# A change to a kernel

A Trainium2 kernel in raw Bass. Each change is traced through the code before it is run; then its result is given, and at the end why.

## The inputs

From the reference program:

~~~python
kernel_name = 'mk_lm_tower_d2_tok_ids256_r4_5f1791'
~~~

The reference program's inputs, by name, type and shape:

~~~text
x: int32 [128, 128]
fside_BS_outcomes: float32 [128, 128]
fside_BS_timestamps: float32 [128, 128]
L0_tok_h_q: float32 [25000, 64]
L0_tok_W_o: float32 [1]
L0_tok_W_dt: float32 [1]
L0_tok_W_proj_w: float32 [64, 66]
L0_tok_W_proj_b: float32 [64]
L0_tok_ln_g: float32 [64]
L0_tok_ln_b: float32 [64]
L0_attn_E: float32 [64, 256]
L0_attn_Dx: float32 [256, 64]
L0_attn_Dy: float32 [256, 64]
L0_ffn_gamma: float32 [64]
L0_ffn_beta: float32 [64]
L0_ffn_Wr: float32 [64, 8]
L0_ffn_br: float32 [8]
L0_ffn_W1: float32 [8, 64, 128]
L0_ffn_b1: float32 [8, 128]
L0_ffn_W2: float32 [8, 128, 64]
L0_ffn_b2: float32 [8, 64]
L1_attn_Wq: float32 [64, 64]
L1_attn_bq: float32 [64]
L1_attn_Wk: float32 [64, 64]
L1_attn_bk: float32 [64]
L1_attn_Wv: float32 [64, 64]
L1_attn_bv: float32 [64]
L1_attn_Wo: float32 [64, 64]
L1_attn_bo: float32 [64]
L1_ffn_Wg: float32 [64, 8]
L1_ffn_bg: float32 [8]
L1_ffn_W1: float32 [8, 64, 256]
L1_ffn_b1: float32 [8, 256]
L1_ffn_W2: float32 [8, 256, 64]
L1_ffn_b2: float32 [8, 64]
~~~

## The kernel

This version passes the check below. Parts that the changes do not touch are left out, as marked.

~~~python
from contextlib import ExitStack
import concourse.bass as bass
from concourse import mybir
ALU = mybir.AluOpType
ACT = mybir.ActivationFunctionType
AX = mybir.AxisListType
F32 = mybir.dt.float32
F32R = mybir.dt.float32r
I32 = mybir.dt.int32
U32 = mybir.dt.uint32
P = 128
G = 4
D = 64
N = 256
NCH = N // P
NE = 8
GT = G * P
EPS = 1e-5
DECAY = 0.97
TINY = 1e-12
LAYERS = 2
class Order:
    def __init__(self, eng, sem):
        self.eng, self.sem, self.n = eng, sem, 0
    def one(self):
        self.n += 1
        return 1
    def restart(self):
        if self.n:
            self.eng.wait_ge(self.sem, self.n)
            self.eng.sem_clear(self.sem)
            self.n = 0
class Weights:
    pass
def tower(nc, a, out):
    B = a["x"].shape[0]
    NG = B // G
    TOK = B * P
    NQ = a["L0_tok_h_q"].shape[0]
    H1 = a["L1_ffn_W1"].shape[2]
    ctx = ExitStack()
    with ctx:
        def sb(name, shape, dt=F32):
            return ctx.enter_context(nc.sbuf_tensor(name, shape, dt))
        def ps(name, shape):
            return ctx.enter_context(nc.psum_tensor(name, shape, F32))
        def sem(name):
            return ctx.enter_context(nc.semaphore(name))
        w = Weights()
        w.h_all = sb("h_all", [P, B, D])
        w.gates = [nc.dram_tensor(f"gates{layer}", (NE, TOK), F32).ap() for layer in range(2)]
# ... lines 52 to 68 left out
        w.f0_wr, w.f0_br = sb("f0_wr", [P, NE]), sb("f0_br", [P, NE])
        C1 = H1 // P
        w.f1_w1_hi, w.f1_w1_lo = sb("f1_w1_hi", [P, NE * H1], F32R), sb("f1_w1_lo", [P, NE * H1], F32R)
        w.f1_w2 = sb("f1_w2", [P, NE, C1, D])
        w.f1_b1 = sb("f1_b1", [P, NE, C1])
# ... lines 74 to 89 left out
def _setup(nc, a, w, B, NQ, stage):
    def sb(name, shape, dt=F32):
        return stage.enter_context(nc.sbuf_tensor(name, shape, dt))
    def sem(name):
        return stage.enter_context(nc.semaphore(name))
    bank = [stage.enter_context(nc.psum_tensor(f"st_bank{i}", [P, 512], F32)) for i in range(7)]
# ... lines 96 to 119 left out
    def row(ap, n):
        return ap.rearrange("(o d) -> o d", o=1).broadcast_to([n, ap.shape[0]])
    def col(ap):
        return ap.rearrange("(d o) -> d o", o=1)
# ... lines 124 to 165 left out
    ALL = 16 * len(loads)
    with nc.Block() as block:
        @block.sync
        def _(sp):
            with nc.allow_non_contiguous_dma(reason="small weights, once"):
                for dst, src in loads[0::2]:
                    sp.dma_start(dst, src).then_inc(loaded, 16)
        @block.gpsimd
        def _(pool):
            own = Order(pool, g_order)
            nc.gpsimd.memset(w.ident[:], 1.0).then_inc(g_order, own.one())
            nc.gpsimd.memset(w.sel_in[:], 1.0).then_inc(g_order, own.one())
            nc.gpsimd.memset(w.sel_out[:], 1.0).then_inc(g_order, own.one())
            nc.gpsimd.memset(w.mhalf[:], -0.5).then_inc(g_order, own.one())
            nc.gpsimd.memset(w.eps[:], EPS).then_inc(g_order, own.one())
            nc.gpsimd.iota(w.iota_e[:], pattern=[[1, NE]], base=0, channel_multiplier=0,
                           allow_small_or_imprecise_dtypes=True).then_inc(g_order, own.one())
            nc.gpsimd.iota(lnmask[:], pattern=[[1, P]], base=-1, channel_multiplier=-1,
                           allow_small_or_imprecise_dtypes=True).then_inc(g_order, own.one())
            nc.gpsimd.memset(slot[:], DECAY).then_inc(g_order, own.one())
            pool.wait_ge(g_order, own.n)
            nc.gpsimd.affine_select(out=w.ident[:], in_=w.ident[:], compare_op=ALU.is_equal, fill=0.0,
                                    base=0, pattern=[[-1, P]], channel_multiplier=1).then_inc(g_order, own.one())
            nc.gpsimd.affine_select(out=w.sel_in[:], in_=w.sel_in[:], compare_op=ALU.is_equal, fill=0.0,
                                    base=0, pattern=[[1, G], [-1, G]], channel_multiplier=0).then_inc(g_order, own.one())
            nc.gpsimd.affine_select(out=w.sel_out[:], in_=w.sel_out[:], compare_op=ALU.is_equal,
                                    fill=0.0, base=0, pattern=[[-1, G], [0, P]], channel_multiplier=1).then_inc(g_order, own.one())
            nc.gpsimd.tensor_scalar(w_full[:], lnmask[:], 0.0, None, ALU.max).then_inc(g_order, own.one())
            pool.wait_ge(g_order, own.n)
            nc.gpsimd.tensor_tensor(slot[:], slot[:], w_full[:], ALU.pow).then_inc(g_order, own.one())
            pool.wait_ge(g_order, own.n)
            nc.gpsimd.affine_select(out=w.decay[:], in_=slot[:], compare_op=ALU.is_ge, fill=0.0,
                                    base=-1, pattern=[[1, P]], channel_multiplier=-1).then_inc(made, 1)
        @block.tensor
        def _(pe):
            pe.wait_ge(loaded, ALL)
            pe.wait_ge(made, 1)
            pe.wait_ge(built, 1)
            idn, idd = w.ident[:], w.ident[0:D, 0:D]
            for k in range(3):
                nc.tensor.transpose(bank[6 if k == 2 else 0][:, k * P:(k + 1) * P], natural[:, k, :], idn)
            for c in range(NCH):
                nc.tensor.transpose(bank[1][:, c * P:(c + 1) * P], dx2[:, c, :], idn)
                nc.tensor.transpose(bank[1][:, (2 + c) * P:(3 + c) * P], dy2[:, c, :], idn)
                nc.tensor.transpose(bank[2][:, c * D:(c + 1) * D], e_n[:, c * P:(c + 1) * P], idd)
            nc.tensor.transpose(bank[2][0:D + 2, P:P + D], wproj_n[:], idd)
            nc.tensor.transpose(bank[3][:, 0:P], wqk2[:], idn)
            nc.tensor.transpose(bank[3][0:D, P:P + D], wo_n[:], idd).then_inc(moved, 1)
            for e in range(NE):
                nc.tensor.matmul(bank[4][:, e:e + 1], w1a[0:D, e * P:(e + 1) * P], beta[0:D, :], start=True, stop=True)
            nc.tensor.matmul(bank[4][:, NE:2 * NE], beta_b[:], wr0[0:D, :], start=True, stop=True).then_inc(moved, 1)
            pe.wait_ge(built, 2)
            nc.tensor.matmul(bank[5][:, 0:D], wvb[:, 0:2 * D], wo_t[:], start=True, stop=True)
            nc.tensor.matmul(bank[5][:, D:2 * D], beta_b[:], wo_t[:], start=True, stop=True).then_inc(moved, 1)
        @block.scalar
        def _(act):
            with nc.allow_non_contiguous_dma(reason="small weights, once"):
                for dst, src in loads[1::2]:
                    act.dma_start(dst, src).then_inc(loaded, 16)
            act.wait_ge(moved, 1)
            own = Order(act, a_order)
            nc.scalar.activation(logt[:], bank[6][:, 2 * P:3 * P], ACT.Abs).then_inc(a_order, own.one())
            act.wait_ge(a_order, own.n)
            nc.scalar.activation(w.feat_all[:, :, 1], logt[:], ACT.Ln, bias=1.0).then_inc(a_order, own.one())
            act.wait_ge(a_order, own.n)
            nc.scalar.activation(logt[:, 0:1], logt[:, 0:1], ACT.Copy).then_inc(made, 1)
        @block.vector
        def _(dve):
            own = Order(dve, order)
            dve.wait_ge(loaded, ALL)
            nc.vector.tensor_copy(beta_b[:], beta[0:D, 0:1].to_broadcast([D, P])).then_inc(order, own.one())
            dve.wait_ge(order, own.n)
            nc.vector.tensor_copy(natural[:, 0, :], idx_raw[:]).then_inc(built, 1)
            nc.vector.tensor_scalar(w.f0_wr[:], wr0[:], gamma[:, 0:1], None, ALU.mult).then_inc(order, own.one())
            nc.vector.tensor_copy(w.f1_w1_hi[:], w1b[:]).then_inc(order, own.one())
            dve.wait_ge(order, own.n)
            nc.vector.tensor_tensor(w.f1_w1_lo[:], w1b[:], w.f1_w1_hi[:].bitcast(F32), ALU.subtract).then_inc(order, own.one())
            dve.wait_ge(moved, 1)
            nc.vector.tensor_scalar(w.idx_all[:], bank[0][:, 0:P], 0.0, float(NQ - 1), ALU.max, ALU.min).then_inc(order, own.one())
            nc.vector.tensor_copy(w.feat_all[:, :, 0], bank[0][:, P:2 * P]).then_inc(order, own.one())
            for src, hi, lo in ((bank[1][:, 0:N], w.dx_hi, w.dx_lo), (bank[1][:, N:2 * N], w.dy_hi, w.dy_lo),
                                (bank[3][:, 0:P], w.wqk_hi, w.wqk_lo)):
                nc.vector.tensor_copy(hi[:], src).then_inc(order, own.one())
                dve.wait_ge(order, own.n)
                nc.vector.tensor_tensor(lo[:], src, hi[:].bitcast(F32), ALU.subtract).then_inc(order, own.one())
            nc.vector.tensor_copy(w.et[:], bank[2][:, 0:P].rearrange("p (c d) -> p c d", c=NCH)).then_inc(order, own.one())
            nc.vector.tensor_copy(w.wproj[0:D + 2, :], bank[2][0:D + 2, P:P + D]).then_inc(order, own.one())
            nc.vector.tensor_copy(w.wv2[:, D:D + 1], bank[3][:, 0:1]).then_inc(order, own.one())
            nc.vector.tensor_copy(w.wv2[:, D + 1:D + 2], bank[3][:, D:D + 1]).then_inc(order, own.one())
            nc.vector.tensor_copy(wo_t[:], bank[3][0:D, P:P + D]).then_inc(order, own.one())
            dve.wait_ge(moved, 2)
            nc.vector.tensor_copy(beta_b[:], scale_b[0:D, 0:1].to_broadcast([D, P])).then_inc(order, own.one())
            dve.wait_ge(order, own.n)
            nc.vector.tensor_copy(w.bv2[:, D:D + 2], bq0[:]).then_inc(built, 1)
            nc.vector.tensor_tensor(w.f0_b1[:, :, 0], bank[4][:, 0:NE], w.f0_b1[:, :, 0], ALU.add).then_inc(order, own.one())
            nc.vector.tensor_tensor(w.f0_br[:], bank[4][:, NE:2 * NE], w.f0_br[:], ALU.add).then_inc(order, own.one())
            nc.vector.tensor_scalar(w1a[:], w1a[:], gamma[:, 0:1], None, ALU.mult).then_inc(order, own.one())
            dve.wait_ge(order, own.n)
            nc.vector.tensor_copy(w.f0_w1_hi[:], w1a[:]).then_inc(order, own.one())
            dve.wait_ge(order, own.n)
            nc.vector.tensor_tensor(w.f0_w1_lo[:], w1a[:], w.f0_w1_hi[:].bitcast(F32), ALU.subtract).then_inc(order, own.one())
            dve.wait_ge(moved, 3)
            nc.vector.tensor_copy(w.wv2[:, 0:D], bank[5][:, 0:D]).then_inc(order, own.one())
            nc.vector.tensor_copy(w.bv2[:, 0:D], bank[5][:, D:2 * D]).then_inc(order, own.one())
            dve.wait_ge(made, 2)
            dve.wait_ge(order, own.n)
            nc.vector.tensor_scalar(w.feat_all[:, :, 0], w.feat_all[:, :, 0], w_feat[:, 0:1], None,
                                    ALU.mult).then_inc(order, own.one())
            nc.vector.tensor_scalar(w.feat_all[:, :, 1], w.feat_all[:, :, 1], w_feat[:, 1:2], None,
                                    ALU.mult).then_inc(order, own.one())
            dve.wait_ge(order, own.n)
            nc.vector.tensor_scalar(w.feat_all[:], w.feat_all[:], -5.0, 5.0, ALU.max, ALU.min).then_inc(order, own.one())
            dve.wait_ge(order, own.n)
K = 8
def turns(eng, steps, NG, own):
    lanes = -(-steps // K)
    first = lanes - 1 + (lanes - 1) % 2
    def iteration(it, odd):
        for slot in range(K):
            for lane in reversed(range(lanes)):
                g = it - lane
                if lane * K + slot < steps and not (isinstance(g, int) and not 0 <= g < NG):
                    yield lane * K + slot, g, (odd + lane) % 2
        own.restart()
    for it in range(first):
        yield from iteration(it, it % 2)
    with eng.Fori(first // 2, NG // 2) as pair:
        for u in range(2):
            yield from iteration(pair * 2 + u, u)
    for it in range(NG, NG + lanes - 1):
        yield from iteration(it, it % 2)
def some(count):
    return not (isinstance(count, int) and count <= 0)
def held(eng, value):
    return value if isinstance(value, int) else eng.snap(value)
def parity_count(g, q, each):
    return each * (g // 2 + 1) if isinstance(g, int) else g * (each // 2) + (each - q * (each // 2))
def wide(ap, n):
    return ap.unsqueeze(2).to_broadcast([ap.shape[0], ap.shape[1], n])
def rows(ap, n):
    return ap.unsqueeze(1).to_broadcast([ap.shape[0], n, ap.shape[1]])
(GATHER, _1, T1, PROJ, Z1, STATS2, E2, D2,
 _8, T2, U, _11, S, _13, R, _15,
 GRAM, _17, A, Z3, D3, T3, _22, Y,
 V, H1, STATS5, V5, Z5, D5, T4, _31,
 GATE, W, WT, F0, _36, F1, _38, F2,
 F2A, F3, F3A, F4, SUM, _45, _46, TF) = range(48)
def _layer0(nc, a, w, NG, stage, out):
    def sb(name, shape, dt=F32):
        return stage.enter_context(nc.sbuf_tensor(name, shape, dt))
    def ps(name, shape):
        return stage.enter_context(nc.psum_tensor(name, shape, F32))
    def sem(name):
        return stage.enter_context(nc.semaphore(name))
    xin = [sb(f"xin{q}", [P, G, D + 4]) for q in range(2)]
    idx_g = sb("idx_g", [P, 2, G], I32)
    xt = sb("xt", [D + 3, GT])
    st = {k: sb(f"st{k}", [P, G, 2]) for k in range(1, 6)}
    bn = {k: sb(f"bn{k}", [P, G, 6]) for k in range(1, 6)}
    ve = {k: sb(f"ve{k}", [P, G]) for k in range(1, 6)}
    rs = {k: sb(f"rs{k}", [P, G]) for k in range(1, 6)}
    nb = {k: sb(f"nb{k}", [P, G]) for k in range(1, 6)}
    z = {k: sb(f"z{k}", [P, G, D]) for k in range(1, 6)}
    vn = {k: sb(f"vn{k}", [P, G]) for k in (2, 5)}
    rn = {k: sb(f"rn{k}", [P, G]) for k in (2, 5)}
    rr5 = sb("rr5", [P, G])
    zg = sb("zg", [P, G, D])
    h0 = sb("h0", [P, G, D])
    h1 = sb("h1", [P, G, D])
    lnv = [sb(f"lnv{q}", [P, G, D]) for q in range(2)]
    split = {k: sb(f"split{k}", [P, G, 2 * D], F32R) for k in (2, 3, 5)}
    et_in = sb("et_in", [P, GT], F32R)
    at_in = sb("at_in", [P, GT], F32R)
    xs = [sb(f"xs{q}", [P, GT], F32R) for q in range(2)]
    u = sb("u", [P, NCH, GT])
    m_c, r_c, s_c = (sb(n, [G, P]) for n in ("m_c", "r_c", "s_c"))
    sig = sb("sig", [G, P + 1])
    ab = sb("ab", [P, GT])
    d_in = sb("d_in", [P, NCH, GT])
    x = [sb(f"x{q}", [P, NCH, GT]) for q in range(2)]
    pm = sb("pm", [P, GT])
    y = sb("y", [P, NCH, GT])
    logits, top = sb("logits", [P, G, NE]), sb("top", [P, G, NE])
    ix, ixf = sb("ix", [P, G, NE], U32), sb("ixf", [P, G, 2])
    gap, th, wt2 = sb("gap", [P, G]), sb("th", [P, G]), sb("wt2", [P, G, 2])
    eq = sb("eq", [P, 2, G, NE])
    gate = sb("gate", [P, G, NE])
    gt = sb("gt", [G * NE, P])
    wb = [sb(f"wb{q}", [P, NE // 2, GT]) for q in range(2)]
    hid = sb("hid", [P, 2, 2, GT])
    part = sb("part", [P, 2, GT])
    acc = [sb(f"acc{q}", [P, GT]) for q in range(2)]
    p_t, p_tm, p_gr = ps("p_t", [P, 512]), ps("p_tm", [P, 2 * G, D]), ps("p_gr", [P, 512])
    p_u, p_h, p_y = ps("p_u", [P, NCH, GT]), ps("p_h", [P, 2, GT]), ps("p_y", [P, GT])
    gathered = [sem(f"gathered{q}") for q in range(2)]
    idx_ready, feat_ready = sem("idx_ready"), sem("feat_ready")
    t1_ready, xt_ready, proj_ready = sem("t1_ready"), sem("xt_ready"), sem("proj_ready")
    stats = {k: sem(f"stats{k}") for k in range(1, 6)}
    rstd = {k: sem(f"rstd{k}") for k in range(1, 6)}
    bias = {k: sem(f"bias{k}") for k in range(1, 6)}
    z_ready = {k: sem(f"z_ready{k}") for k in range(1, 6)}
    vn_ready = {k: sem(f"vn_ready{k}") for k in (2, 5)}
    rn_ready = {k: sem(f"rn_ready{k}") for k in (2, 5)}
    h0_ready, lnv_ready = sem("h0_ready"), sem("lnv_ready")
    split_ready = {k: sem(f"split_ready{k}") for k in (2, 3, 5)}
    t_ready = {k: sem(f"t_ready{k}") for k in (2, 3, 5)}
    in_ready = {k: sem(f"in_ready{k}") for k in (2, 3, 5)}
    u_psum, u_ready = sem("u_psum"), sem("u_ready")
    s_ready, r_ready, r_psum, ab_ready = sem("s_ready"), sem("r_ready"), sem("r_psum"), sem("ab_ready")
    x_ready, gram_ready, pm_ready, a_ready = sem("x_ready"), sem("gram_ready"), sem("pm_ready"), sem("a_ready")
    y_psum, y_ready, v_ready, h1_ready = sem("y_psum"), sem("y_ready"), sem("v_ready"), sem("h1_ready")
    logit_psum, gap_ready, th_ready = sem("logit_psum"), sem("gap_ready"), sem("th_ready")
    gate_ready, gt_psum, gt_stored = sem("gate_ready"), sem("gt_psum"), sem("gt_stored")
    wb_loaded = [sem(f"wb_loaded{q}") for q in range(2)]
    up_psum, hid_ready, down_psum = sem("up_psum"), sem("hid_ready"), sem("down_psum")
    part_ready, acc_ready, tf_ready, h2_ready = sem("part_ready"), sem("acc_ready"), sem("tf_ready"), sem("h2_ready")
    d_own, a_own, p_own, t_own, s_own = sem("d_own"), sem("a_own"), sem("p_own"), sem("t_own"), sem("s_own")
    ones_ready = sem("ones_ready")
    stored = sem("stored")
    NPAIR = NE // 2
    def ahead(g, n):
        return min(g + n, NG) if isinstance(g, int) else g + n
    def seqs(g):
        return w.h_all[:, bass.ds(g * G, G), :]
    with nc.Block() as block:
        @block.gpsimd
        def _(pool):
            own = Order(pool, p_own)
            for q in range(2):
                last = nc.gpsimd.memset(xin[q][:, :, D + 2:D + 4], 1.0)
            last.then_inc(ones_ready, 1)
            def power(k, src):
                nc.gpsimd.tensor_tensor(ve[k][:], src, w.eps[:], ALU.add).then_inc(p_own, own.one())
                pool.wait_ge(p_own, own.n)
            for step, g, q in turns(pool, TF + 1, NG, own):
                if step == GATHER:
                    if some(g - 1):
                        pool.wait_ge(t1_ready, g - 1)
                    nc.gpsimd.tensor_copy(idx_g[:, q, :], w.idx_all[:, bass.ds(g * G, G)]).then_inc(p_own, own.one())
                    nc.gpsimd.tensor_copy(xin[q][:, :, D:D + 2],
                                          w.feat_all[:, bass.ds(g * G, G), :]).then_inc(feat_ready, 1)
                    pool.wait_ge(p_own, own.n)
                    for j in range(G):
                        nc.gpsimd.indirect_dma_start(
                            out=xin[q][:, j, 0:D], out_offset=None, in_=a["L0_tok_h_q"],
                            in_offset=bass.IndirectOffsetOnAxis(ap=idx_g[:, q, j:j + 1], axis=0),
                        ).then_inc(gathered[q], 16)
                if step in (PROJ, STATS2, A, V, STATS5):
                    k = {PROJ: 1, STATS2: 2, A: 3, V: 4, STATS5: 5}[step]
                    pool.wait_ge(stats[k], g + 1)
                    power(k, st[k][:, :, 1])
                    nc.gpsimd.tensor_tensor(rs[k][:], ve[k][:], w.mhalf[:], ALU.pow).then_inc(rstd[k], 1)
                if step == Z1:
                    pool.wait_ge(z_ready[1], g + 1)
                    nc.gpsimd.tensor_tensor(zg[:], z[1][:], rows(w.lng[:], G), ALU.mult).then_inc(p_own, own.one())
                    pool.wait_ge(p_own, own.n)
                    nc.gpsimd.tensor_tensor(h0[:], zg[:], rows(w.lnb[:], G), ALU.add).then_inc(h0_ready, 1)
                if step in (E2, V5):
                    k = {E2: 2, V5: 5}[step]
                    pool.wait_ge(vn_ready[k], g + 1)
                    power(k, vn[k][:])
                    nc.gpsimd.tensor_tensor(rn[k][:], ve[k][:], w.mhalf[:], ALU.pow).then_inc(rn_ready[k], 1)
                if step == T2:
                    pool.wait_ge(z_ready[2], g + 1)
                    pool.wait_ge(rn_ready[2], g + 1)
                    nc.gpsimd.tensor_tensor(lnv[q][:], z[2][:], wide(rn[2][:], D), ALU.mult).then_inc(lnv_ready, 1)
                if step in (F2A, F3A, SUM):
                    p = {F2A: 1, F3A: 2, SUM: 3}[step]
                    pool.wait_ge(part_ready, g * NPAIR + (p + 1))
                    if p > 1:
                        pool.wait_ge(acc_ready, g * (NPAIR - 1) + (p - 1))
                    nc.gpsimd.tensor_tensor(acc[q][:], acc[q][:], part[:, p % 2, :], ALU.add).then_inc(acc_ready, 1)
        @block.tensor
        def _(pe):
            own = Order(pe, t_own)
            def transposes(src, width):
                for j in range(G):
                    last = nc.tensor.transpose(p_t[0:width, j * P:(j + 1) * P], src(j), w.ident[:])
                return last
            def stacked(dst, hi, lo, moving):
                nc.tensor.matmul(dst, hi, moving, start=True, stop=False)
                return nc.tensor.matmul(dst, lo, moving, start=False, stop=True)
            def down(g, p):
                pe.wait_ge(hid_ready, g * NE + (2 * p + 2))
                if some(g * NPAIR + p):
                    pe.wait_ge(part_ready, g * NPAIR + p)
                for half in range(2):
                    last = nc.tensor.matmul(p_y[half * D:half * D + D, :], w.f0_w2[:, 2 * p + half, 0, :],
                                            hid[:, p % 2, half, :], start=True, stop=True)
                last.then_inc(down_psum, 1)
            pe.wait_ge(ones_ready, 1)
            for step, g, q in turns(pe, TF + 1, NG, own):
                if step == T1:
                    pe.wait_ge(gathered[q], parity_count(g, q, 16 * G))
                    pe.wait_ge(feat_ready, g + 1)
                    transposes(lambda j: xin[q][:, j, 0:D + 3], D + 3).then_inc(t1_ready, 1)
                if step == PROJ:
                    pe.wait_ge(xt_ready, g + 1)
                    for j in range(G):
                        last = nc.tensor.matmul(p_tm[:, j, :], xt[:, j * P:(j + 1) * P], w.wproj[:],
                                                start=True, stop=True)
                    last.then_inc(proj_ready, 1)
                if step in (T2, T3, T4):
                    k = {T2: 2, T3: 3, T4: 5}[step]
                    pe.wait_ge(split_ready[k], g + 1)
                    if step == T4:
                        pe.wait_ge(in_ready[3], ahead(g, 2))
                    transposes(lambda j: split[k][:, j, :].bitcast(F32), P).then_inc(t_ready[k], 1)
                if step == U:
                    pe.wait_ge(in_ready[2], g + 1)
                    for c in range(NCH):
                        cols = slice(c * P, (c + 1) * P)
                        last = stacked(p_u[:, c, :], w.dx_hi[:, cols], w.dx_lo[:, cols], et_in[:])
                    last.then_inc(u_psum, 1)
                if step == S:
                    pe.wait_ge(u_ready, g + 1)
                    for j in range(G):
                        for c in range(NCH):
                            last = nc.tensor.matmul(p_u[0:G, 0, 0:P], w.sel_in[:, j, :], u[:, c, j * P:(j + 1) * P],
                                                    start=(j + c == 0), stop=(j == G - 1 and c == NCH - 1))
                    last.then_inc(s_ready, 1)
                if step == R:
                    pe.wait_ge(r_ready, g + 1)
                    for j in range(G):
                        last = nc.tensor.matmul(p_gr[:, j * P:(j + 1) * P], w.sel_out[:, j, :], r_c[:],
                                                start=True, stop=True)
                    last.then_inc(r_psum, 1)
                if step == GRAM:
                    pe.wait_ge(x_ready, g + 1)
                    for j in range(G):
                        tile = slice(j * P, (j + 1) * P)
                        for c in range(NCH):
                            last = nc.tensor.matmul(p_gr[:, tile], x[q][:, c, tile], x[q][:, c, tile],
                                                    start=(c == 0), stop=(c == NCH - 1))
                    last.then_inc(gram_ready, 1)
                if step == A:
                    pe.wait_ge(pm_ready, g + 1)
                    pe.wait_ge(lnv_ready, g + 1)
                    for j in range(G):
                        last = nc.tensor.matmul(p_gr[:, j * D:(j + 1) * D], pm[:, j * P:(j + 1) * P], lnv[q][:, j, :],
                                                start=True, stop=True)
                    last.then_inc(a_ready, 1)
                if step == Y:
                    pe.wait_ge(in_ready[3], g + 1)
                    for c in range(NCH):
                        cols = slice(c * P, (c + 1) * P)
                        last = stacked(p_u[:, c, :], w.dy_hi[:, cols], w.dy_lo[:, cols], at_in[:])
                    last.then_inc(y_psum, 1)
                if step == V:
                    pe.wait_ge(y_ready, g + 1)
                    for j in range(G):
                        for c in range(NCH):
                            last = nc.tensor.matmul(p_tm[:, j, :], y[:, c, j * P:(j + 1) * P], w.et[:, c, :],
                                                    start=(c == 0), stop=(c == NCH - 1))
                    last.then_inc(v_ready, 1)
                if step == GATE:
                    pe.wait_ge(in_ready[5], g + 1)
                    pe.wait_ge(y_ready, ahead(g, 2))
                    for j in range(G):
                        last = nc.tensor.matmul(p_u[:, 0, j * NE:(j + 1) * NE],
                                                xs[q][:, j * P:(j + 1) * P].bitcast(F32), w.f0_wr[:],
                                                start=True, stop=True)
                    last.then_inc(logit_psum, 1)
                if step == WT:
                    pe.wait_ge(gate_ready, g + 1)
                    pe.wait_ge(z_ready[4], ahead(g, 2))
                    nc.tensor.transpose(p_tm[0:G * NE, 0:2, :].rearrange("p a d -> p (a d)"), gate[:].rearrange("p g e -> p (g e)"),
                                        w.ident[:]).then_inc(gt_psum, 1)
                if step in (F0, F1, F2, F3, F4):
                    p = (F0, F1, F2, F3, F4).index(step)
                    if p:
                        down(g, p - 1)
                    if p < NPAIR:
                        for half in range(2):
                            cols = slice((2 * p + half) * P, (2 * p + half + 1) * P)
                            last = stacked(p_h[:, half, :], w.f0_w1_hi[:, cols], w.f0_w1_lo[:, cols], xs[q][:])
                            last.then_inc(up_psum, 1)
                if step == TF:
                    pe.wait_ge(acc_ready, g * (NPAIR - 1) + (NPAIR - 1))
                    pe.wait_ge(in_ready[5], ahead(g, 3))
                    transposes(lambda j: acc[q][:, j * P:(j + 1) * P], P).then_inc(tf_ready, 1)
        @block.scalar
        def _(act):
            own = Order(act, a_own)
            def normalise(k, src, scale, offset):
                for j in range(G):
                    last = nc.scalar.activation(z[k][:, j, :], src(j), ACT.Identity, scale=scale[:, j:j + 1],
                                                bias=offset[:, j:j + 1])
                last.then_inc(z_ready[k], 1)
            nc.scalar.activation(th[:], w.eps[:], ACT.Gelu).then_inc(a_own, own.one())
            act.wait_ge(a_own, own.n)
            for step, g, q in turns(act, TF + 1, NG, own):
                if step == T1:
                    act.wait_ge(t1_ready, g + 1)
                    nc.scalar.activation(xt[:], p_t[0:D + 3, :], ACT.Identity).then_inc(xt_ready, 1)
                if step == Z1:
                    act.wait_ge(bias[1], g + 1)
                    normalise(1, lambda j: p_tm[:, j, :], rs[1], nb[1])
                if step == E2:
                    act.wait_ge(bias[2], g + 1)
                    normalise(2, lambda j: h0[:, j, :], rs[2], nb[2])
                    nc.scalar.activation(seqs(g), h0[:], ACT.Identity).then_inc(a_own, own.one())
                if step == Z3:
                    act.wait_ge(bias[3], g + 1)
                    normalise(3, lambda j: p_gr[:, j * D:(j + 1) * D], rs[3], nb[3])
                if step == H1:
                    act.wait_ge(bias[4], g + 1)
                    normalise(4, lambda j: p_tm[:, j, :], rs[4], nb[4])
                if step == Z5:
                    act.wait_ge(bias[5], g + 1)
                    normalise(5, lambda j: h1[:, j, :], rr5, nb[5])
                if step in (T2, T3, T4):
                    k, dst = {T2: (2, et_in), T3: (3, at_in), T4: (5, xs[q])}[step]
                    act.wait_ge(t_ready[k], g + 1)
                    nc.scalar.activation(dst[:], p_t[:], ACT.Identity).then_inc(in_ready[k], 1)
                if step == U:
                    act.wait_ge(u_psum, g + 1)
                    nc.scalar.activation(u[:], p_u[:], ACT.Relu).then_inc(u_ready, 1)
                if step == R:
                    act.wait_ge(r_psum, g + 1)
                    nc.scalar.activation(ab[:], p_gr[:], ACT.Copy, scale=DECAY).then_inc(ab_ready, 1)
                if step == GATE:
                    act.wait_ge(gap_ready, g + 1)
                    nc.scalar.activation(th[:], gap[:], ACT.Tanh, scale=0.5).then_inc(th_ready, 1)
                if step == WT:
                    act.wait_ge(gt_psum, g + 1)
                    if some(g * 16):
                        act.wait_ge(gt_stored, g * 16)
                    nc.scalar.activation(gt[:], p_tm[0:G * NE, 0:2, :].rearrange("p a d -> p (a d)"), ACT.Identity).then_inc(a_own, own.one())
                    if some((g - 1) * NPAIR):
                        act.wait_ge(part_ready, (g - 1) * NPAIR)
                    act.wait_ge(a_own, own.n)
                    act.dma_start(w.gates[0][:, bass.ds(g * GT, GT)].rearrange("e (j t) -> j e t", j=G),
                                  gt[:]).then_inc(gt_stored, 16)
                if step in (F0, F1, F2, F3):
                    p = (F0, F1, F2, F3, F4).index(step)
                    for half in range(2):
                        e = 2 * p + half
                        act.wait_ge(up_psum, g * NE + (e + 1))
                        nc.scalar.activation(hid[:, p % 2, half, :], p_h[:, half, :], ACT.Gelu,
                                             bias=w.f0_b1[:, e, 0:1]).then_inc(hid_ready, 1)
        @block.vector
        def _(dve):
            own = Order(dve, d_own)
            def moments(k, src):
                for j in range(G):
                    last = nc.vector.bn_stats(bn[k][:, j, :], src(j))
                last.then_inc(d_own, own.one())
                dve.wait_ge(d_own, own.n)
                for j in range(G):
                    last = nc.vector.bn_aggr(st[k][:, j, :], bn[k][:, j, :])
                last.then_inc(stats[k], 1)
            def offset(k, scale):
                nc.vector.scalar_tensor_tensor(nb[k][:], st[k][:, :, 0], -1.0, scale[:], ALU.mult,
                                               ALU.mult).then_inc(bias[k], 1)
            def normal_variance(k):
                nc.vector.tensor_tensor(vn[k][:], rs[k][:], rs[k][:], ALU.mult).then_inc(d_own, own.one())
                dve.wait_ge(d_own, own.n)
                nc.vector.tensor_tensor(vn[k][:], vn[k][:], st[k][:, :, 1], ALU.mult).then_inc(vn_ready[k], 1)
            def parts(k):
                nc.vector.tensor_copy(split[k][:, :, 0:D], z[k][:]).then_inc(d_own, own.one())
                dve.wait_ge(d_own, own.n)
                nc.vector.tensor_tensor(split[k][:, :, D:2 * D], z[k][:], split[k][:, :, 0:D].bitcast(F32),
                                        ALU.subtract).then_inc(split_ready[k], 1)
            nc.vector.memset(sig[:, 0:1], 0.0).then_inc(d_own, own.one())
            dve.wait_ge(d_own, own.n)
            for step, g, q in turns(dve, TF + 1, NG, own):
                if step == PROJ:
                    dve.wait_ge(proj_ready, g + 1)
                    moments(1, lambda j: p_tm[:, j, :])
                if step == STATS2:
                    dve.wait_ge(h0_ready, g + 1)
                    moments(2, lambda j: h0[:, j, :])
                if step == A:
                    dve.wait_ge(a_ready, g + 1)
                    moments(3, lambda j: p_gr[:, j * D:(j + 1) * D])
                if step == V:
                    dve.wait_ge(v_ready, g + 1)
                    moments(4, lambda j: p_tm[:, j, :])
                if step == STATS5:
                    dve.wait_ge(h1_ready, g + 1)
                    moments(5, lambda j: h1[:, j, :])
                if step in (Z1, E2, Z3, H1):
                    k = {Z1: 1, E2: 2, Z3: 3, H1: 4}[step]
                    dve.wait_ge(rstd[k], g + 1)
                    offset(k, rs[k])
                if step == E2:
                    normal_variance(2)
                if step == V5:
                    dve.wait_ge(rstd[5], g + 1)
                    normal_variance(5)
                if step == Z5:
                    dve.wait_ge(rn_ready[5], g + 1)
                    nc.vector.tensor_tensor(rr5[:], rs[5][:], rn[5][:], ALU.mult).then_inc(d_own, own.one())
                    dve.wait_ge(d_own, own.n)
                    offset(5, rr5)
                if step in (D2, D3, D5):
                    k = {D2: 2, D3: 3, D5: 5}[step]
                    dve.wait_ge(z_ready[k], g + 1)
                    parts(k)
                if step == S:
                    dve.wait_ge(s_ready, g + 1)
                    nc.vector.tensor_copy(s_c[:], p_u[0:G, 0, 0:P]).then_inc(d_own, own.one())
                    dve.wait_ge(d_own, own.n)
                    nc.vector.tensor_tensor_scan(m_c[:], s_c[:], s_c[:], 0.0, ALU.max, ALU.max).then_inc(d_own, own.one())
# ... lines 671 to 694 left out
                if step == Y:
                    dve.wait_ge(y_psum, g + 1)
                    nc.vector.scalar_tensor_tensor(y[:], p_u[:], 0.0, x[q][:], ALU.max, ALU.mult).then_inc(y_ready, 1)
                if step == H1:
                    dve.wait_ge(z_ready[4], g + 1)
                    nc.vector.tensor_tensor(h1[:], seqs(g), z[4][:], ALU.add).then_inc(h1_ready, 1)
                    nc.vector.tensor_tensor(seqs(g), seqs(g), z[4][:], ALU.add).then_inc(d_own, own.one())
                if step == GATE:
                    dve.wait_ge(logit_psum, g + 1)
                    nc.vector.tensor_tensor(logits[:], p_u[:, 0, 0:G * NE].rearrange("p (j e) -> p j e", j=G),
                                            rows(w.f0_br[:], G), ALU.add).then_inc(d_own, own.one())
                    dve.wait_ge(d_own, own.n)
# ... lines 707 to 711 left out
                if step == W:
# ... lines 713 to 728 left out
                    dve.wait_ge(d_own, own.n)
                    nc.vector.tensor_tensor(gate[:], eq[:, 0, :, :], eq[:, 1, :, :], ALU.add).then_inc(gate_ready, 1)
                if step in (F1, F2, F3, F4):
                    p = (F1, F2, F3, F4).index(step)
                    dve.wait_ge(down_psum, g * NPAIR + (p + 1))
                    if p == 0:
                        dve.wait_ge(wb_loaded[q], parity_count(g, q, 32))
                        if some(g - 1):
                            dve.wait_ge(tf_ready, g - 1)
                    elif p == 1:
                        if some(g * (NPAIR - 1)):
                            dve.wait_ge(acc_ready, g * (NPAIR - 1))
                    elif p == NPAIR - 1:
                        if some(g * (NPAIR - 1) + (p - 2)):
                            dve.wait_ge(acc_ready, g * (NPAIR - 1) + (p - 2))
                    dst = part[:, p % 2, :] if p else acc[q][:]
                    nc.vector.scalar_tensor_tensor(dst, p_y[:], w.f0_b2[:, p:p + 1], wb[q][:, p, :], ALU.add,
                                                   ALU.mult).then_inc(part_ready, 1)
                if step == TF:
                    dve.wait_ge(tf_ready, g + 1)
                    halves = p_t[:].rearrange("p (j two d) -> p two j d", j=G, two=2)
                    nc.vector.tensor_tensor(seqs(g), seqs(g), halves[:, 0], ALU.add).then_inc(d_own, own.one())
                    dve.wait_ge(d_own, own.n)
                    nc.vector.tensor_tensor(seqs(g), seqs(g), halves[:, 1], ALU.add).then_inc(h2_ready, 1)
        @block.sync
        def _(sp):
            own = Order(sp, s_own)
            for step, g, q in turns(sp, TF + 1, NG, own):
                if step == WT:
                    cols = bass.ds(held(sp, g * GT), GT)
                    sp.wait_ge(gt_stored, g * 16 + 16)
                    for half in range(2):
                        src = w.gates[0].rearrange("(p two) t -> two p t", two=2)[half][:, cols]
                        sp.dma_start(wb[q][half * D:half * D + D, :, :],
                                     src.unsqueeze(0).to_broadcast([D, NPAIR, GT])).then_inc(wb_loaded[q], 16)
            if out is not None:
                sp.wait_ge(h2_ready, NG)
                sp.dma_start(out.rearrange("b t d -> t b d"), w.h_all[:]).then_inc(stored, 16)
                sp.wait_ge(stored, 16)
# ... lines 768 to 772 left out
def _layer1(nc, a, w, NG, stage, out):
    def sb(name, shape, dt=F32):
        return stage.enter_context(nc.sbuf_tensor("l1_" + name, shape, dt))
    def ps(name, shape):
        return stage.enter_context(nc.psum_tensor("l1_" + name, shape, F32))
    def sem(name):
        return stage.enter_context(nc.semaphore("l1_" + name))
# ... lines 780 to 800 left out
    eq = sb("eq", [P, 2, G, NE])
    gate = sb("gate", [P, G, NE])
    gt = sb("gt", [G * NE, P])
    wb = [sb(f"wb{q}", [P, NE // 2, GT]) for q in range(2)]
    hid = sb("hid", [P, 4, 2, GT])
    part = sb("part", [P, 2, GT])
    acc = [sb(f"acc{q}", [P, GT]) for q in range(2)]
    p_t, p_sc, p_gr = ps("p_t", [P, 512]), ps("p_sc", [P, 512]), ps("p_gr", [P, 512])
# ... lines 809 to 811 left out
    bias = {k: sem(f"bias{k}") for k in range(2)}
    z_ready = {k: sem(f"z_ready{k}") for k in range(2)}
    split_ready = {k: sem(f"split_ready{k}") for k in range(2)}
    t_ready = {k: sem(f"t_ready{k}") for k in range(2)}
    in_ready = {k: sem(f"in_ready{k}") for k in range(2)}
    qk_psum, v_psum, q_ready, k_ready, v_ready = (sem(n) for n in ("qk_psum", "v_psum", "q_ready", "k_ready", "v_ready"))
    score_psum, top_ready, prob_ready, pt_psum, pt_ready = (
# ... lines 819 to 824 left out
    part_ready, acc_ready, tf_ready, h4_ready = sem("part_ready"), sem("acc_ready"), sem("tf_ready"), sem("h4_ready")
    d_own, a_own, p_own, t_own, s_own = sem("d_own"), sem("a_own"), sem("p_own"), sem("t_own"), sem("s_own")
    stored = sem("stored")
    NPAIR = NE // 2
    CH = w.f1_w2.shape[2]
    NST = NPAIR * CH
    assert M_FLAST == M_F0 + NST + 1
    H1 = CH * P
    def seqs(g):
        return w.h_all[:, bass.ds(g * G, G), :]
    def ahead(g, n):
        return min(g + n, NG) if isinstance(g, int) else g + n
    with nc.Block() as block:
        @block.gpsimd
        def _(pool):
            own = Order(pool, p_own)
            for step, g, q in turns(pool, M_TF + 1, NG, own):
                if step in (L_STATS, M_STATS):
                    k = (L_STATS, M_STATS).index(step)
                    pool.wait_ge(stats[k], g + 1)
                    nc.gpsimd.tensor_tensor(ve[k][:], st[k][:, :, 1], w.eps[:], ALU.add).then_inc(p_own, own.one())
                    pool.wait_ge(p_own, own.n)
                    nc.gpsimd.tensor_tensor(rs[k][:], ve[k][:], w.mhalf[:], ALU.pow).then_inc(rstd[k], 1)
                if step == L_T:
                    pool.wait_ge(z_ready[0], g + 1)
                    nc.gpsimd.tensor_tensor(seqs(g), seqs(g), rows(w.bo[:], G), ALU.add).then_inc(hb_ready, 1)
                if M_F0 < step <= M_SUM and (step - M_F0 - 2) % CH == 0:
                    p = (step - M_F0 - 2) // CH - 1
                    if p > 0:
                        pool.wait_ge(part_ready, g * NPAIR + (p + 1))
                        nc.gpsimd.tensor_tensor(acc[q][:], acc[q][:], part[:, p % 2, :], ALU.add).then_inc(acc_ready, 1)
                        if p < NPAIR - 1:
                            if some(g * (NPAIR - 1) + p):
                                pool.wait_ge(acc_ready, g * (NPAIR - 1) + p)
        @block.tensor
        def _(pe):
            own = Order(pe, t_own)
            def transposes(src):
                for j in range(G):
                    last = nc.tensor.transpose(p_t[:, j * P:(j + 1) * P], src(j), w.ident[:])
                return last
            def stacked(dst, hi, lo, moving):
                nc.tensor.matmul(dst, hi, moving, start=True, stop=False)
                return nc.tensor.matmul(dst, lo, moving, start=False, stop=True)
            for step, g, q in turns(pe, M_TF + 1, NG, own):
                if step in (L_T, M_T):
                    k = (L_T, M_T).index(step)
                    pe.wait_ge(split_ready[k], g + 1)
                    if k:
                        pe.wait_ge(in_ready[0], ahead(g, 2))
                    transposes(lambda j: split[k][:, j, :].bitcast(F32)).then_inc(t_ready[k], 1)
                if step == L_QKV:
                    pe.wait_ge(in_ready[0], g + 1)
                    stacked(p_sc[:], w.wqk_hi[:], w.wqk_lo[:], xa[:]).then_inc(qk_psum, 1)
                    for j in range(G):
# ... lines 880 to 899 left out
                if step == M_GATE:
                    pe.wait_ge(in_ready[1], g + 1)
                    pe.wait_ge(v_ready, ahead(g, 2))
                    for j in range(G):
                        last = nc.tensor.matmul(p_gr[:, j * NE:(j + 1) * NE],
# ... lines 905 to 907 left out
                if step == M_WT:
                    pe.wait_ge(gate_ready, g + 1)
                    nc.tensor.transpose(p_gr[0:G * NE, 0:P], gate[:].rearrange("p g e -> p (g e)"),
                                        w.ident[:]).then_inc(gt_psum, 1)
                if M_F0 <= step <= M_FLAST:
                    s = step - M_F0
                    if s >= 2:
                        p, c = divmod(s - 2, CH)
                        pe.wait_ge(hid_ready, g * NST + (s - 1))
                        if c == 0:
                            if some(g * NPAIR + p):
                                pe.wait_ge(part_ready, g * NPAIR + p)
                        for half in range(2):
# ... lines 921 to 924 left out
                    if s < NST:
                        p, c = divmod(s, CH)
                        for half in range(2):
                            at = (2 * p + half) * H1 + c * P
                            last = stacked(p_h[:, s % 2, half, :], w.f1_w1_hi[:, at:at + P], w.f1_w1_lo[:, at:at + P],
                                           xs[q][:])
                            last.then_inc(up_psum, 1)
                if step == M_TF:
                    pe.wait_ge(acc_ready, g * (NPAIR - 1) + (NPAIR - 1))
                    pe.wait_ge(pt_ready, ahead(g, M_TF // K))
                    transposes(lambda j: acc[q][:, j * P:(j + 1) * P]).then_inc(tf_ready, 1)
        @block.scalar
        def _(act):
            own = Order(act, a_own)
            for step, g, q in turns(act, M_TF + 1, NG, own):
                if step in (L_Z, M_Z):
                    k = (L_Z, M_Z).index(step)
                    act.wait_ge(bias[k], g + 1)
                    offset = nb[k]
                    if step == L_Z:
                        offset = offset0
                        nc.scalar.activation(offset0[:], nb[0][:], ACT.Identity).then_inc(a_own, own.one())
                        act.wait_ge(a_own, own.n)
                    for j in range(G):
                        src = h3[:, j, :] if k else w.h_all[:, bass.ds(g * G + j, 1), :]
                        last = nc.scalar.activation(z[k][:, j, :], src, ACT.Identity, scale=rs[k][:, j:j + 1],
                                                    bias=offset[:, j:j + 1])
                    last.then_inc(z_ready[k], 1)
                if step in (L_T, M_T):
                    k, dst = ((0, xa), (1, xs[q]))[step == M_T]
                    act.wait_ge(t_ready[k], g + 1)
                    nc.scalar.activation(dst[:], p_t[:], ACT.Identity).then_inc(in_ready[k], 1)
                if step == L_QKV:
                    act.wait_ge(qk_psum, g + 1)
                    nc.scalar.activation(qt[:], p_sc[0:D, :], ACT.Identity, bias=w.bqk[0:D, :]).then_inc(q_ready, 1)
                if step == L_EXP:
                    act.wait_ge(top_ready, g + 1)
                    for j in range(G):
                        tile = slice(j * P, (j + 1) * P)
                        last = nc.scalar.activation(prob[:, tile], p_sc[:, tile], ACT.Exp, bias=nmax[:, j:j + 1],
                                                    scale=float(D) ** -0.5, accum_out=total[:, j:j + 1])
                    last.then_inc(prob_ready, 1)
                if step == L_PT:
                    act.wait_ge(pt_psum, g + 1)
                    nc.scalar.activation(pt[:], p_t[:], ACT.Identity).then_inc(pt_ready, 1)
                if step == M_GATE:
                    act.wait_ge(gap_ready, g + 1)
                    nc.scalar.activation(th[:], gap[:], ACT.Tanh, scale=0.5).then_inc(th_ready, 1)
                if step == M_WT:
                    act.wait_ge(gt_psum, g + 1)
                    if some(g * 16):
                        act.wait_ge(gt_stored, g * 16)
                    nc.scalar.activation(gt[:], p_gr[0:G * NE, 0:P], ACT.Identity).then_inc(a_own, own.one())
                    if some((g - 1) * NPAIR):
                        act.wait_ge(part_ready, (g - 1) * NPAIR)
                    act.wait_ge(a_own, own.n)
                    act.dma_start(w.gates[1][:, bass.ds(g * GT, GT)].rearrange("e (j t) -> j e t", j=G),
                                  gt[:]).then_inc(gt_stored, 16)
                if M_F0 <= step < M_F0 + NST:
                    s = step - M_F0
                    p, c = divmod(s, CH)
                    for half in range(2):
                        act.wait_ge(up_psum, g * (2 * NST) + (2 * s + half + 1))
                        last = nc.scalar.activation(hid[:, s % 4, half, :], p_h[:, s % 2, half, :], ACT.Gelu,
                                                    bias=w.f1_b1[:, 2 * p + half, c:c + 1])
                        if half:
                            last.then_inc(hid_ready, 1)
        @block.vector
        def _(dve):
            own = Order(dve, d_own)
            for step, g, q in turns(dve, M_TF + 1, NG, own):
# ... lines 996 to 1012 left out
                if step in (L_D, M_D):
                    k = (L_D, M_D).index(step)
                    dve.wait_ge(z_ready[k], g + 1)
                    nc.vector.tensor_copy(split[k][:, :, 0:D], z[k][:]).then_inc(d_own, own.one())
                    dve.wait_ge(d_own, own.n)
# ... lines 1018 to 1058 left out
                if step == M_W:
# ... lines 1060 to 1075 left out
                    dve.wait_ge(d_own, own.n)
                    nc.vector.tensor_tensor(gate[:], eq[:, 0, :, :], eq[:, 1, :, :], ALU.add).then_inc(gate_ready, 1)
                if M_F0 + CH < step <= M_FLAST and (step - M_F0 - 1) % CH == 0:
                    p = (step - M_F0 - 1) // CH - 1
                    dve.wait_ge(down_psum, g * NPAIR + (p + 1))
                    if p == 0:
                        dve.wait_ge(wb_loaded[q], parity_count(g, q, 32))
                        if some(g - 1):
                            dve.wait_ge(tf_ready, g - 1)
                    elif p == 1:
                        if some(g * (NPAIR - 1)):
                            dve.wait_ge(acc_ready, g * (NPAIR - 1))
                    elif p == NPAIR - 1:
                        if some(g * (NPAIR - 1) + (p - 2)):
                            dve.wait_ge(acc_ready, g * (NPAIR - 1) + (p - 2))
                    dst = part[:, p % 2, :] if p else acc[q][:]
# ... lines 1092 to 1100 left out
        def _(sp):
            own = Order(sp, s_own)
            for step, g, q in turns(sp, M_TF + 1, NG, own):
                if step == M_WT:
                    cols = bass.ds(held(sp, g * GT), GT)
                    sp.wait_ge(gt_stored, g * 16 + 16)
                    for half in range(2):
                        src = w.gates[1].rearrange("(p two) t -> two p t", two=2)[half][:, cols]
                        sp.dma_start(wb[q][half * D:half * D + D, :, :],
                                     src.unsqueeze(0).to_broadcast([D, NPAIR, GT])).then_inc(wb_loaded[q], 16)
                if step == M_TF:
                    sp.wait_ge(h4_ready, g + 1)
                    sp.dma_start(out[bass.ds(g * G, G), :, :].rearrange("b t d -> t b d"), seqs(g)).then_inc(stored, 16)
            sp.wait_ge(stored, 16 * NG)
def kernel(**inputs):
# ... lines 1116 to 1121 left out
    for name, value in inputs.items():
        value = _np.ascontiguousarray(value)
        arrays[f"in_{name}"] = value
        aps[name] = nc.dram_tensor(f"in_{name}", value.shape, _mybir.dt.from_np(value.dtype), kind="ExternalInput").ap()
    shape = (*inputs["x"].shape, inputs["L0_tok_h_q"].shape[1])
    out = nc.dram_tensor("out", shape, _mybir.dt.float32, kind="ExternalOutput").ap()
# ... lines 1128 to 1130 left out
~~~

## The check

Each version is built for the chip and then run in the instruction-level simulator with its race detector on. The run must end, and the outputs must be finite and agree with the reference within bounds. A version can fail by a data race, a semaphore race, a deadlock, NaN or inf, wrong values, a read of memory that it has not written, or a refusal by the build. The simulator fills memory that was never written with NaN and refuses most reads of bytes that still belong to an earlier tile.

## Change 1, to the kernel above

~~~diff
--- before.py
+++ after.py
@@ -307,9 +307,9 @@
 (GATHER, _1, T1, PROJ, Z1, STATS2, E2, D2,
  _8, T2, U, _11, S, _13, R, _15,
  GRAM, _17, A, Z3, D3, T3, _22, Y,
- V, H1, STATS5, V5, Z5, D5, T4, _31,
- GATE, W, WT, F0, _36, F1, _38, F2,
- F2A, F3, F3A, F4, SUM, _45, _46, TF) = range(48)
+ V, H1, STATS5, V5, Z5, D5, _30, T4,
+ GATE, W, _34, WT, F0, F1, _38, F2,
+ F2A, F3, F3A, F4, SUM, _45, TF) = range(47)
 def _layer0(nc, a, w, NG, stage, out):
     def sb(name, shape, dt=F32):
         return stage.enter_context(nc.sbuf_tensor(name, shape, dt))
@@ -469,7 +469,8 @@
                     k = {T2: 2, T3: 3, T4: 5}[step]
                     pe.wait_ge(split_ready[k], g + 1)
                     if step == T4:
-                        pe.wait_ge(in_ready[3], ahead(g, 2))
+                        if some(g - 1):
+                            pe.wait_ge(h2_ready, g - 1)
                     transposes(lambda j: split[k][:, j, :].bitcast(F32), P).then_inc(t_ready[k], 1)
                 if step == U:
                     pe.wait_ge(in_ready[2], g + 1)
@@ -528,8 +529,8 @@
                     last.then_inc(logit_psum, 1)
                 if step == WT:
                     pe.wait_ge(gate_ready, g + 1)
-                    pe.wait_ge(z_ready[4], ahead(g, 2))
-                    nc.tensor.transpose(p_tm[0:G * NE, 0:2, :].rearrange("p a d -> p (a d)"), gate[:].rearrange("p g e -> p (g e)"),
+                    pe.wait_ge(u_ready, ahead(g, 4))
+                    nc.tensor.transpose(p_u[0:G * NE, 1, 0:P], gate[:].rearrange("p g e -> p (g e)"),
                                         w.ident[:]).then_inc(gt_psum, 1)
                 if step in (F0, F1, F2, F3, F4):
                     p = (F0, F1, F2, F3, F4).index(step)
@@ -542,7 +543,7 @@
                             last.then_inc(up_psum, 1)
                 if step == TF:
                     pe.wait_ge(acc_ready, g * (NPAIR - 1) + (NPAIR - 1))
-                    pe.wait_ge(in_ready[5], ahead(g, 3))
+                    pe.wait_ge(in_ready[3], ahead(g, 4))
                     transposes(lambda j: acc[q][:, j * P:(j + 1) * P], P).then_inc(tf_ready, 1)
         @block.scalar
         def _(act):
@@ -591,7 +592,7 @@
                     act.wait_ge(gt_psum, g + 1)
                     if some(g * 16):
                         act.wait_ge(gt_stored, g * 16)
-                    nc.scalar.activation(gt[:], p_tm[0:G * NE, 0:2, :].rearrange("p a d -> p (a d)"), ACT.Identity).then_inc(a_own, own.one())
+                    nc.scalar.activation(gt[:], p_u[0:G * NE, 1, 0:P], ACT.Identity).then_inc(a_own, own.one())
                     if some((g - 1) * NPAIR):
                         act.wait_ge(part_ready, (g - 1) * NPAIR)
                     act.wait_ge(a_own, own.n)
~~~

### Trace

1. The hunks in order.
 - Step table: T4 moves 30→31, WT 34→35, F0 35→36, TF 47→46, and the range becomes 47.
 - PE T4: the wait on `in_ready[3]` is replaced by a wait on `h2_ready`, only if `some(g - 1)`. It concerns bank `p_t`.
 - PE WT: the destination moves from `p_tm` to `p_u[0:32, 1, 0:128]`, and the wait from `z_ready[4]` to `u_ready` at g+4.
 - PE TF: the wait moves from `in_ready[5]` g+3 to `in_ready[3]` g+4. It concerns `p_t`.
 - ACT WT: the source of `gt` becomes the same `p_u` slice.

2. Schedule. The names count 0 to 46, and `lanes` = ceil(47/8) = 6, as before. `first` = 5 + 1 = 6, so iterations 0 to 5 have integer g. Within a slot the lanes run from 5 down to 0, with g = it − lane.
 - Slot 0: F2A, GATE, V, GRAM, GATHER.
 - Slot 1: F3, W, H1, T2.
 - Slot 2: F3A, STATS5, A, U, T1.
 - Slot 3: F4, WT, V5, Z3, PROJ.
 - Slot 4: SUM, F0, Z5, D3, S, Z1.
 - Slot 5: F1, D5, T3, STATS2.
 - Slot 6: TF, R, E2.
 - Slot 7: F2, T4, Y, D2.

3. WT's new operands. `p_u` is [P, 2, 512] fp32, so index 1 is its second 2 KiB bank. The transpose writes 32 partitions by 128 fp32 columns from a 128×32 fp32 input, and ACT reads the same shape into `gt` [32, 128]. PE writing PSUM and ACT reading it are legal.

4. Is bank 1 of `p_u` free at WT? At it=10, WT has g=6 and waits `u_ready` ≥ 10. U(9), issued at slot 2, is counted as 10 by ACT's Relu, so its read is over. Y(7) of iteration 9 was read by DVE, and GATE(6) waits `y_ready` ≥ 8, which is Y(7). The next writer of the bank is Y(8) at slot 7. It waits `in_ready[3]` ≥ 9, raised by ACT's T3 copy at slot 5, behind ACT's WT read at slot 3. The Trainium skill's PSUM page calls ScalarE's queue strict FIFO. In the tail the clamp to NG asks only for increments that exist. Closed.

5. The removed `z_ready[4]` wait: does PROJ still find `p_tm` free? V(it−3) writes `p_tm` at slot 0, and DVE's moments and ACT's H1 normalise read it. PROJ(it) at slot 3 waits `pe.wait_ge(xt_ready, g + 1)`. ACT raises that at slot 2, after its H1 at slot 1, which itself waits on `bias[4]`, downstream of DVE's moments. The readers are covered.

6. WT's `gate_ready` wait used to come before U within slot 2. It now comes at slot 3, after U. Could U(it−1) overwrite the logits in `p_u` bank 0 while DVE's GATE(it−4) reads them? PE's A(it−2) stands ahead of U in slot 2 and waits `pm_ready`. That increment answers `gram_ready`, sent by PE's GRAM at slot 0. The DVE lines that raise `pm_ready` are left out, but they must follow that GRAM and are expected in DVE's GRAM step, lane 2, after its GATE, lane 4. Likely covered, and not needed for the finding.

7. TF on `p_t`. The PE write order in an iteration is now T2, T1, T3, TF, T4. At it=10, TF has g=5 and waits `in_ready[3]` ≥ 9; the preceding writer T3(8) is counted as 9. In the tail, at it=NG+3, TF(NG−2) follows T4(NG−1), and GATE(NG−1) has waited `in_ready[5]` ≥ NG. At it=NG+4, TF(NG−1) waits for the final `acc_ready`. That depends on DVE's F4 part, issued after DVE's TF(NG−2) reads. No gap there.

8. T2 and T1 on `p_t`. T2(it−1) follows T4(it−4) of the previous iteration. GATE(it−4) at slot 0 waits `in_ready[5]` ≥ it−3, exactly that copy. U waits `in_ready[2]` before T1, and PROJ waits `xt_ready` before T3. All three hold.

9. T4 in the steady state. At it=10, T4 has g=7; the preceding `p_t` writer is TF(5), whose reader DVE raises `h2_ready` to 6. The new wait is `h2_ready` ≥ g−1 = 6, which is right. At it=5, g=2 waits for 1, and TF(0) exists. No cycle appears: DVE's TF at slot 6 needs only `tf_ready`, and PE issued TF before T4.

10. What protects T4 in the first trips? At it=3, T4 has g=0. TF would have g=−2 and is skipped by `turns`, so the preceding writer of `p_t` is T3(1) at slot 5. Its reader is ACT's `nc.scalar.activation(dst[:], p_t[:], ACT.Identity)`, which raises `in_ready[3]` to 2. The old wait at T4(0) was exactly `in_ready[3]` ≥ 2. Now `some(-1)` is False, so no wait is issued. At it=4, g=1, `some(0)` is also False, TF(−1) is absent, and T3(2) precedes.

11. Does another PE wait between T3(1) and T4(0) cover the read?
 - T4's `split_ready[5]` ≥ 1 comes from DVE's D5(0), which waits `z_ready[5]`. ACT raises that at slot 4, before its T3 copy at slot 5.
 - R(2) at slot 6 waits `r_ready` ≥ 3, raised in left-out DVE lines. ACT's next work after the T3 copy is R, which waits `r_psum` and so follows PE's R. No later ACT signal can feed `r_ready`; only `in_ready[3]` itself could, and nothing in the S chain uses its data.
 - Y(1), which waits `in_ready[3]` ≥ 2, is lane 2 of slot 7 and comes after T4 in lane 3.
 - TF's new `in_ready[3]` wait is not issued, because TF is absent.

12. At it=4, F2(0) precedes T4(1). Its `down(0, 1)` waits `hid_ready` ≥ 4 and `part_ready` ≥ 1. ACT's F1 work for hid 3 and 4 is lane 4 of slot 5, ahead of its T3 copy in lane 2. DVE's F1 part waits on `down_psum`, `wb_loaded` and the like, not on that copy. It is uncovered too.

13. The consequence: T4(0) transposes 512 columns into `p_t` with nothing holding it behind ACT's read of T3(1). Both touch the same bank and all quadrants. The PSUM page states that a TensorE write and a ScalarE read of one bank × quadrant are not arbitrated and need a semaphore. The bytes are also overwritten, so `at_in` could be damaged, but the missing order is what the detector meets first.

14. Weighing. WT's move to `p_u`, PROJ, TF and the steady-state T4 all look ordered. The fault is T4 at g=0 and g=1, where the new wait is skipped and the old one is gone. It is a missing order on a PSUM bank whatever the timing. Wrong values would be only a possible later effect, and no deadlock shows. The forecast is a data race on `p_t` during warm-up.

Verdict before the run: it fails with a data race (chance of passing: 6 in 100).

### Result

The version failed with a data race.

~~~text
PsumBankConflict: PSUM bank conflict (core 0): PE WRITE(p_t) and the earlier Activation READ(p_t) both use PSUM bank 0, partitions 0-31, and nothing orders them: the earlier instruction is Activation instruction #90 and engine PE is only synchronized with Activation instructions through #85.
Prior Instruction I-1953 : ACT Activation wait:S[t_ready3]>=2 out=[dt.float32r@at_in_set:[[512, 128], [1, 512]]] in=[dt.float32@p_t_set:[[512, 128], [1, 512]], 0, 1, 0] func=ActivationFunctionType.Identity  update:S[in_ready3]++1
Current Instruction I-977 :  PE Matmult wait:S[split_ready5]>=1 out=[dt.float32@p_t_set:[[512, 128], [1, 128]]] in=[dt.float32@ident_set:[[128, 128], [1, 128]], dt.float32@split5_set:[[512, 128], [1, 128]]] start_tensor_calc=True stop_tensor_calc=True is_transpose=True tile_size=(128, 128) tile_position=(0, 0) 
~~~

## Trying a fix

Trace steps 10 and 11 found this fault. `t_ready3` ≥ 2 marks Activation #90, which is T3(1) reading `p_t` into `at_in`; `split_ready5` ≥ 1 marks PE's T4(0). PE is synchronized only through #85. The repair supplies `in_ready[3]` wherever the new wait is skipped.

~~~diff
--- before.py
+++ after.py
@@ -472,4 +472,6 @@
                         if some(g - 1):
                             pe.wait_ge(h2_ready, g - 1)
+                        else:
+                            pe.wait_ge(in_ready[3], ahead(g, 2))
                     transposes(lambda j: split[k][:, j, :].bitcast(F32), P).then_inc(t_ready[k], 1)
                 if step == U:
~~~

T4(0) and T4(1) now wait for counts 2 and 3, raised by ACT's copies of T3(1) and T3(2), both requested earlier, so no cycle arises. From g=2, TF's own wait covers T3 and `h2_ready` covers TF's reader. No memory or semaphore is added. The remaining risk is a hidden fault around WT's new place in `p_u`, where U against DVE's logits read likely rests on left-out `pm_ready` lines. Chance of passing: 90 in 100.

The patched version passed the check.

The run confirms that the conditional wait cures the fault: `else:` puts `in_ready[3]` back for g=0 and g=1, so the patch gives up no part of the change, only the freedom of those two T4 trips to pass ACT's read. WT's move, TF's new wait and the new step table passed only together, and the patched version was not run on a chip. Layer 1's M_T needs no mending: its `in_ready[0]` wait is unconditional.

## Why change 1 failed

The rule is in the message and in the Trainium skill's PSUM page: a TensorE write and a ScalarE read of one bank and quadrant need an order. Before the change, `pe.wait_ge(in_ready[3], ahead(g, 2))` supplied it on every T4. Nothing forces one here, so a chip is exposed too, to `PSUM_COLLISION` or to wrong data read into `at_in`; whether the two meet in time was not run.

The trace in hindsight. Steps 10 and 11 decided it: the skipped wait at g=0, and the search for another PE wait between T3(1) and T4(0). Step 9's steady count holds: at it=10, T4 has g=7 and asks for 6, which TF(5) supplies.

Steps 6 and 11 leaned on left-out DVE lines, for `pm_ready` and `r_ready`. The message settles the second, since no wait had brought PE as far as ACT's read; the pass of the patched version raised no objection on the first. Step 12's pair at g=1 is not named in the message, and the patched version orders it too. That pass also reports nothing against the moves of WT to `p_u` and of TF, in the simulator only.

To carry over. When a wait on a PSUM bank's last reader is swapped for one that names the reader of a writer now placed in between, trace the warm-up and tail trips in which that writer is absent or the wait is skipped, and check whether an earlier reader is then left unordered.
